# A change to a kernel

A Trainium2 kernel in raw Bass. Each change is traced through the code before it is run; then its result is given, and at the end why.

## The inputs

From the reference program:

~~~python
kernel_name = 'mk_xattn_ffn_d1_seqx_r4_355d5a'
~~~

The reference program's inputs, by name, type and shape:

~~~text
x: float32 [32, 128, 256]
ctx_1024: float32 [32, 128, 256]
L0_xattn_Wq: float32 [256, 256]
L0_xattn_bq: float32 [256]
L0_xattn_Wk: float32 [256, 256]
L0_xattn_bk: float32 [256]
L0_xattn_Wv: float32 [256, 256]
L0_xattn_bv: float32 [256]
L0_xattn_Wo: float32 [256, 256]
L0_xattn_bo: float32 [256]
L0_xattn_alpha: float32 [1, 16, 1, 1]
L0_ffn_Wr: float32 [256, 8]
L0_ffn_W1: float32 [8, 256, 1024]
L0_ffn_b1: float32 [8, 1024]
L0_ffn_W2: float32 [8, 1024, 256]
L0_ffn_b2: float32 [8, 256]
~~~

## The kernel

This version passes the check below. Parts that the changes do not touch are left out, as marked.

~~~python
from contextlib import ExitStack
import numpy as np
import concourse.bass as bass
from concourse import mybir
F32, BF16, F16, I32 = mybir.dt.float32, mybir.dt.bfloat16, mybir.dt.float16, mybir.dt.int32
ALU, ACT, AX = mybir.AluOpType, mybir.ActivationFunctionType, mybir.AxisListType
P = 128
NB, D, NH, DK = 32, 256, 16, 16
NP = NB // 2
T = NB * P
DC = D // P
NE, H = 8, 1024
# ... lines 13 to 15 left out
SLOT = TWO * P
NSLOT = 2 * T // SLOT + NE - 1
REGION = T + SLOT
REC = D + NE + 1
NSPLIT = 3
STRIP = 32
RROWS = NSPLIT * STRIP
VC = 32
X_SCALE = 2.0 ** 11
QK_SCALE = 2.0 ** 12
ONE = 1 << 23
# ... lines 27 to 33 stand in the diff
    "act_tanh": ["th0", "t20", "th1", "t21", "th2", "t22", "th3", "t23"],
    "dve_max": ["tw0", "tm0", "tw1", "tm1", "tw2", "tm2", "tw3", "tm3"],
    "pool_max": ["mh0", "ml0", "mh1", "ml1", "mh2", "ml2", "mh3", "ml3"],
    "pe_turn": ["ta0", "tt0", "ta1", "tt1", "ta2", "tt2", "ta3", "tt3"],
    "act_exp": ["ex00", "ex01", "ex10", "ex11", "ex20", "ex21", "ex30", "ex31"],
    "pe_values": ["pv0", "pv1", "pv2", "pv3"],
    "pe_first0": ["xct0", "qk0", "v0"],
    "pe_first1": ["xct1", "qk1", "v1"],
    "pe_stack0": ["stq0", "stk0"],
    "pe_stack1": ["stq1", "stk1"],
    "dve_second0": ["x10", "lm0ve"],
    "dve_second1": ["x11", "lm1ve"],
# ... lines 46 to 59 stand in the diff
    sems = {}
    def sig(event):
        name = PLACE[event][0] if event in PLACE else event
        if name not in sems:
            sems[name] = ctx.enter_context(nc.semaphore(name))
        return sems[name]
    def at(event, count):
        _, i, m = PLACE.get(event, ("", 0, 1))
        return sig(event), (count - 1) * m + i + 1
    def dma(event, count):
        return sig(event), 16 * count
# ... lines 71 to 75 left out
    xrec_d = nc.dram_tensor("xrec", [NE * REGION + SLOT, REC], I32).ap()
    w2s_d = nc.dram_tensor("w2s", [NE, P, 2 * HC * D], F16).ap()
    def alloc(stack, name, shape, dt):
        return stack.enter_context(nc.sbuf_tensor(name, shape, dt))
    def bank(name, shape, dt):
        return ctx.enter_context(nc.psum_tensor(name, shape, dt))
# ... lines 82 to 88 left out
    acc_cnt = alloc(ctx, "acc_cnt", [P, NE], BF16)
    ebase = alloc(ctx, "ebase", [P, 4, NE], F32)
    cnt_f = alloc(ctx, "cnt_f", [P, NE], F32)
    ones_b = alloc(ctx, "ones_b", [P, P], BF16)
# ... lines 93 to 114 left out
    def turn(what, p):
        return gen[place[what, p] % 3]
# ... lines 117 to 123 left out
    with ExitStack() as a:
# ... lines 125 to 127 left out
        wo_sb = alloc(a, "wo_sb", [P, DC, D], F32)
        wr_sb = alloc(a, "wr_sb", [P, DC, NE], F32)
        bqk = alloc(a, "bqk", [RROWS, 2 * D], F32)
        bqt = alloc(a, "bqt", [RROWS, 2 * D], BF16)
        bqp = alloc(a, "bqp", [RROWS, 2 * D], BF16)
# ... lines 133 to 138 stand in the diff
        arec = alloc(a, "arec", [P, 1], I32)
        escale = alloc(a, "escale", [P, 1], F32)
# ... lines 141 to 154 left out
        wdg = alloc(a, "wdg", [P, P], F32)
        wkk = alloc(a, "wkk", [P, 1], I32)
        wsc = alloc(a, "wsc", [P, 1], I32)
        wcl = alloc(a, "wcl", [P, 1], F32)
        pair = lambda name, shape, dt: [alloc(a, f"{name}{b}", shape, dt) for b in range(2)]
# ... lines 160 to 179 left out
        mhl = pair("mhl", [P, 2, 8], BF16)
        negb = alloc(a, "negb", [P, P], BF16)
        pt = pair("pt", [P, 2, 512], F32)
        osb = alloc(a, "osb", [P, 512], F32)
# ... lines 184 to 190 stand in the diff
        rec = pair("rec", [P, 4, REC], I32)
        r = {k: alloc(a, f"r_{k}", [P, 4, NE], F32)
             for k in ("l", "q", "eq", "v", "oh1", "oh2", "w1", "w2", "pos", "m1", "m2")}
        rs = {k: alloc(a, f"rs_{k}", [P, 4], F32)
              for k in ("l1", "l2", "d", "e", "vm", "sm", "v1", "v2", "pos1", "pos2")}
        hot = alloc(a, "hot", [P, 4, NE], BF16)
        acc2 = alloc(a, "acc2", [P, 4, NE], BF16)
        idx = alloc(a, "idx", [P, 2, 4], I32)
# ... lines 199 to 207 left out
        def sync_program(sp):
            for dst, src in ((wq_sb, wq), (wk_sb, wk), (wv_sb, wv), (wo_sb, wo), (wr_sb, wr)):
                sp.dma_start(dst[:, :, :], src.rearrange("(k q) n -> q k n", q=P)).then_inc(sig("set_w"), 16)
            sp.dma_start(b1r[:, :], b1.rearrange("e (m q) -> (e m) q", q=P)).then_inc(sig("set_w"), 16)
            def load(b, p):
                row = (2 * p + b) * P
                if p:
                    sp.wait_ge(*at(f"xn{b}", p))
                sp.dma_start(xin[b][:, :], x[row:row + P, :]).then_inc(sig(f"ldx{b}"), 16)
                if p >= 2:
                    sp.wait_ge(*at(f"v{b}", p - 1))
# ... lines 219 to 225 stand in the diff
                if p:
                    sp.wait_ge(*at("wlo", p))
                if p < NE:
                    src = w1[p:p + 1, :, :].rearrange("o (k q) h -> q (o k) h", q=P)
                else:
                    src = w2[p - NE:p - NE + 1, :, :].rearrange("o (k q) h -> q (o k) h", q=P)
                sp.dma_start(wl[:, :].rearrange("q (k h) -> q k h", k=DC if p < NE else HC), src).then_inc(sig("ldw"), 16)
            def store_x1(b, p):
                sp.wait_ge(*at(f"x1{b}", p + 1))
                row = (2 * p + b) * P
                sp.dma_start(out[row:row + P, :], x1[b][:, :]).then_inc(sig(f"stx{b}"), 16)
            def flat_rows(p):
                for b in range(2):
                    sp.wait_ge(*at(f"rowk{b}", p + 1))
                    if p:
                        sp.wait_ge(*at(f"su{2 * b + 1}", p))
                    for s in range(NSPLIT):
                        dst = uk[b][RROWS + s:RROWS + s + 1, :].rearrange("o (j k) -> o j k", k=P)
                        sp.dma_start(dst, kbr[b][s * STRIP:s * STRIP + NH, :]).then_inc(sig(f"flat{b}"), 16)
            def store_w2(p):
# ... lines 246 to 270 stand in the diff
                        sp.dma_start(xrec_d[row:row + P, :], padrec[:, :]).then_inc(sig("set_pad"), 16)
                    sp.wait_ge(*at("set_dve", 1))
                    sp.dma_start(out[T:T + P, :], zrow[:, :]).then_inc(sig("set_pad"), 16)
            sp.wait_ge(*at("cnt_i", 1))
            for e in range(0, NE, 2):
                row = sp.value_load(cnt_i[0:1, e:e + 1], min_val=0, max_val=T)
                sp.dma_start(xrec_d[bass.ds(row + e * REGION, SLOT), :].rearrange("(i q) w -> q i w", q=P),
                             padrec[:, :].unsqueeze(1).to_broadcast([P, TWO, REC])).then_inc(sig("pad_sp"), 16)
            sp.wait_ge(*dma("pad_sp", NE // 2))
            for b in range(2):
                sp.wait_ge(*dma(f"stx{b}", NP))
            sp.wait_ge(*dma("stw", NE))
            sp.wait_ge(*dma("set_pad", TWO + 1))
        def tensor_program(pe):
            pe.wait_ge(*at("set_pool", 2))
            pe.wait_ge(*dma("set_w", 6))
            pe.transpose(gen[0][:, 0:NE * HC], b1r[:, :], idf[0:NE * HC, 0:NE * HC]).then_inc(sig("set_bt"), 1)
            pe.wait_ge(*dma("set_v", 5))
# ... lines 289 to 295 left out
            for k in range(DC):
                ins = pe.matmul(gen[1][:, 0:D], bv_wide[:, k, :], wo_sb[:, k, :], start=(k == 0), stop=(k == DC - 1))
# ... lines 298 to 304 stand in the diff
                for k in range(DC):
                    ins = pe.transpose(g[:, k * P:(k + 1) * P], xn[b][:, k * P:(k + 1) * P], idf[:, :])
                ins.then_inc(sig(f"xct{b}"), 1)
            def project(b, p):
# ... lines 309 to 313 left out
                pe.wait_ge(*dma(f"ldc{b}_{p % 2}", p // 2 + 1))
# ... lines 315 to 321 left out
            def rows(p):
                pe.wait_ge(*at("parts", p + 1))
                gb = pe_turn(pe, "rows_t", p)[:, :].bitcast(BF16)
                for b in range(2):
                    for i in range(2):
                        o = (2 * b + i) * P
                        ins = pe.transpose(gb[0:RROWS, o:o + P], ar[:, b, i, :], idb[:, :])
                ins.then_inc(sig("rows_t"), 1)
            def stack(b, p):
# ... lines 331 to 343 left out
            def factors(n, p):
                b, h = divmod(n, 2)
                pe.wait_ge(*at(f"rowq{b}", p + 1))
                pe.wait_ge(*dma(f"flat{b}", NSPLIT * (p + 1)))
# ... lines 348 to 354 left out
            def scores(n, p):
# ... lines 356 to 366 left out
            def turned(n, i, p):
# ... lines 368 to 381 left out
            def values(n, p):
# ... lines 383 to 394 left out
            def heads_back(b, p):
                g = pe_turn(pe, f"ob{b}", p)
                pe.wait_ge(*at("osb", 2 * p + b + 1))
                for q in range(4):
                    ins = pe.transpose(g[:, q * P:(q + 1) * P], osb[:, q * P:(q + 1) * P], idf[:, :])
                ins.then_inc(sig("ob"), 1)
            def turn_on(b, p):
                g = pe_turn(pe, f"oc{b}", p)
                pe.wait_ge(*at("on", 2 * p + b + 1))
                for k in range(DC):
                    ins = pe.transpose(g[:, k * P:(k + 1) * P], on[:, k * P:(k + 1) * P], idf[:, :])
# ... lines 406 to 414 stand in the diff
                pe.wait_ge(*at(f"y{b}", p + 1))
                for k in range(DC):
                    ins = pe.transpose(g[:, k * P:(k + 1) * P], xn2[b][:, k * P:(k + 1) * P], idf[:, :])
                ins.then_inc(sig(f"xu{b}"), 1)
            def logits(b, p):
                g = pe_turn(pe, f"lg{b}", p)
                pe.wait_ge(*at("xue", 2 * p + b + 1))
                for k in range(DC):
                    ins = pe.matmul(g[:, 0:NE], xn2t[:, k, :], wr_sb[:, k, :], start=(k == 0), stop=(k == DC - 1))
                ins.then_inc(sig("lg"), 1)
            def ranks(p):
                g = pe_turn(pe, "rank", p)
                pe.wait_ge(*at("racc", p // 2 + 1))
                pe.matmul(g[:, 0:4 * NE], lstrict[:, :], hot[:, :, :].rearrange("p b e -> p (b e)"), start=True, stop=False)
                pe.matmul(g[:, 0:4 * NE], ones_b[:, :], acc2[:, :, :].rearrange("p b e -> p (b e)"),
                          start=False, stop=True).then_inc(sig("rank"), 1)
            def weight_products(p):
                pe.wait_ge(*dma("ldw", p + 1))
# ... lines 433 to 437 left out
                ins.then_inc(sig("wgr"), 1)
            def weight_sum(p):
                g = pe_turn(pe, "wsum", p)
                pe.wait_ge(*at("wss", p + 1))
# ... lines 442 to 517 stand in the diff
        def scalar_program(act):
            for dst, src, n in ((bqk[:, 0:D], bq, RROWS), (bqk[:, D:2 * D], bk, RROWS), (bv_sb[:, :], bv, P),
                                (bo_sb[:, :], bo, P), (al[:, :], alpha, P)):
                act.dma_start(dst, src.partition_broadcast(n)).then_inc(sig("set_v"), 16)
            act.wait_ge(*at("set_pool", 2))
            for b in range(2):
                for i in range(b == 0, NSPLIT):
                    act.dma_start(uk[b][i * STRIP:(i + 1) * STRIP, :], uk[0][0:STRIP, :]).then_inc(sig("set_uk"), 16)
            act.wait_ge(*at("set_a", 6))
            def x_turned(b, p):
                act.wait_ge(*at(f"xct{b}", p + 1))
                if p:
                    act.wait_ge(*at(f"qk{b}", p))
                act.activation(xct[b][:, :, :], turn(f"xct{b}", p)[:, 0:D].rearrange("p (a t) -> p a t", t=P),
                               ACT.Copy).then_inc(sig(f"xce{b}"), 1)
# ... lines 533 to 553 left out
            def stack(b, p):
                act.wait_ge(*at(f"stq{b}", p + 1))
                if p:
                    act.wait_ge(*at(f"su{2 * b + 1}", p))
                act.activation(qt[b][:, :, :], turn(f"qte{b}", p)[:, 0:2 * P].rearrange("p (j t) -> p j t", t=P),
                               ACT.Copy).then_inc(sig(f"qte{b}"), 1)
                act.wait_ge(*at(f"stk{b}", p + 1))
                act.activation(kt[b][:, :, :, :].rearrange("p k o t -> p (k o t)"), turn(f"kte{b}", p)[:, :],
                               ACT.Copy).then_inc(sig(f"kte{b}"), 1)
            def factors(n, p):
                h = n % 2
                act.wait_ge(*at(f"u{n}", p + 1))
                if n >= 2 or p:
                    act.wait_ge(*at(f"tw{n ^ 2}", p + 1 if n >= 2 else p))
                act.activation(th[h][:, :], u_ps[:, :], ACT.Tanh, scale=0.5).then_inc(sig(f"th{n}"), 1)
                act.wait_ge(*at(f"th{n}", p + 1))
                act.activation(th[h][:, :], th[h][:, :], ACT.Square).then_inc(sig(f"t2{n}"), 1)
            def turned(n, i, p):
                act.wait_ge(*at(f"tt{n}" if i else f"ta{n}", p + 1))
                if n >= 2 or p:
                    act.wait_ge(*at(f"pv{n ^ 2}", p + 1 if n >= 2 else p))
                act.activation(pt[n % 2][:, i, :], turn(f"ex{n}{i}", p)[:, :], ACT.Exp,
                               scale=escale[:, :]).then_inc(sig(f"ex{n}{i}"), 1)
            def heads_out(b, p):
                act.wait_ge(*at(f"pv{2 * b + 1}", p + 1))
                if 2 * p + b:
                    act.wait_ge(*at("ob", 2 * p + b))
                act.activation(osb[:, :], pv_ps[:, :], ACT.Copy).then_inc(sig("osb"), 1)
            def o_turned(b, p):
                act.wait_ge(*at("oc", 2 * p + b + 1))
                if 2 * p + b:
                    act.wait_ge(*at("wo", 2 * p + b))
                act.activation(ot[:, :, :], turn(f"oc{b}", p)[:, 0:D].rearrange("p (k t) -> p k t", t=P),
                               ACT.Copy).then_inc(sig("ote"), 1)
            def record_high(b, p):
                if p >= 4:
                    act.wait_ge(*dma("scat", 8 * (p // 2 - 1)))
                act.wait_ge(*at(f"y{b}", p + 1))
                act.activation(rec[p // 2 % 2][:, 2 * (p % 2) + b, :].bitcast(F16)[:, 0:D], xn2[b][:, :], ACT.Copy).then_inc(sig(f"rh{b}"), 1)
# ... lines 593 to 595 left out
                act.activation(xn2t[:, :, :], turn(f"xu{b}", p)[:, 0:D].rearrange("p (k t) -> p k t", t=P),
                               ACT.Copy).then_inc(sig("xue"), 1)
            def route_exp(p):
                act.wait_ge(*at("rd", p // 2 + 1))
                act.activation(rs["e"][:, :], rs["d"][:, :], ACT.Exp).then_inc(sig("re"), 1)
            def weight_high(p):
                act.wait_ge(*at("wsc", p + 1))
                if p > NE:
# ... lines 604 to 659 stand in the diff
                act.dma_start(xrec_d[bass.ds(row + e * REGION, SLOT), :].rearrange("(i q) w -> q i w", q=P),
                              padrec[:, :].unsqueeze(1).to_broadcast([P, TWO, REC])).then_inc(sig("pad_act"), 16)
            act.wait_ge(*dma("pad_act", NE // 2))
        def vector_program(dve):
            steps = 0
            def step(ins):
                nonlocal steps
                steps += 1
                ins.then_inc(sig("own"), 1)
                dve.wait_ge(sig("own"), steps)
# ... lines 670 to 689 left out
            dve.wait_ge(*dma("set_v", 5))
# ... lines 691 to 702 left out
            dve.memset(signs[:, NH:2 * NH], -1.0)
# ... lines 704 to 709 stand in the diff
                row = slice(i * STRIP, i * STRIP + 1)
                dve.tensor_copy(bqt[:, :], bqk[:, :]).then_inc(sig("set_p"), 1)
                dve.wait_ge(*at("set_p", 2 * i + 2))
                dve.tensor_copy(bqp[row, :], bqt[row, :])
                dve.tensor_tensor(bqk[:, :], bqk[:, :], bqt[:, :], ALU.subtract).then_inc(sig("set_p"), 1)
# ... lines 715 to 722 left out
            dve.tensor_reduce(b1ss[:, :], b1q[:, :, :], AX.X, ALU.add).then_inc(sig("set_b"), 1)
# ... lines 724 to 729 stand in the diff
            exponent(b1ss[:, :], kb[:, :])
# ... lines 731 to 742 left out
            def means(b, p):
                dve.wait_ge(*dma(f"ldx{b}", p + 1))
                if p:
                    dve.wait_ge(*at(f"xn{b}", p))
                statistics(xin[b][:, :], b, "ln")
# ... lines 748 to 761 left out
            def logarithms(p):
# ... lines 763 to 769 left out
                if p:
                    dve.wait_ge(*at("rows_t", p))
# ... lines 772 to 780 left out
            def unit_coefficients(p):
# ... lines 782 to 790 left out
            def rows(p):
                gb = turn("rows_t", p)[:, :].bitcast(BF16)
                dve.wait_ge(*at("rows_t", p + 1))
                for b in range(2):
                    if p:
                        dve.wait_ge(*at(f"su{2 * b + 1}", p))
                    dve.tensor_copy(aq[b][0:RROWS, :], gb[0:RROWS, 2 * b * P:(2 * b + 1) * P]).then_inc(sig(f"rowq{b}"), 1)
                    if p:
                        dve.wait_ge(*dma(f"flat{b}", NSPLIT * p))
                    dve.tensor_copy(kbr[b][:, :], gb[0:RROWS, (2 * b + 1) * P:(2 * b + 2) * P]).then_inc(sig(f"rowk{b}"), 1)
            def scores(n, p):
# ... lines 802 to 814 left out
            def heads_back(b, p):
# ... lines 816 to 822 left out
                for h in range(2):
                    ins = dve.tensor_tensor(
                        on[:, h * P:(h + 1) * P].rearrange("p (a j d) -> p a j d", a=4, d=DK),
                        g[:, :, 2 * h:2 * h + 2, 0:DK],
                        rz[:, :, 2 * h:2 * h + 2].unsqueeze(3).to_broadcast([P, 4, 2, DK]), ALU.mult)
# ... lines 828 to 844 stand in the diff
            f = lambda t: r[t][:, :, :]
# ... lines 846 to 852 left out
            def choose(p):
                dve.wait_ge(*at("rl_0", p + 1))
                dve.wait_ge(*at("rl_1", p + 1))
                best("l", 1)
# ... lines 857 to 862 stand in the diff
                step(dve.tensor_scalar(rs["sm"][:, :], rs["e"][:, :], 1.0, None, ALU.add))
                step(dve.reciprocal(rs["v1"][:, :], rs["sm"][:, :]))
                step(dve.tensor_tensor(rs["v2"][:, :], rs["e"][:, :], rs["v1"][:, :], ALU.mult))
                step(dve.tensor_tensor(f("w1"), f("oh1"), wide("v1"), ALU.mult))
                step(dve.tensor_tensor(f("w2"), f("oh2"), wide("v2"), ALU.mult))
                if m >= 2:
                    dve.wait_ge(*dma("scat", 8 * (m - 1)))
                dve.tensor_tensor(rec[m % 2][:, :, :].bitcast(F32)[:, :, D:D + NE], f("w1"), f("w2"), ALU.add)
                for t in range(4):
                    ins = dve.tensor_scalar(rec[m % 2][:, t, D + NE:D + NE + 1], tok[:, :], float(t * P), None, ALU.add)
# ... lines 873 to 885 stand in the diff
                dve.tensor_tensor(f("pos"), turn("rank", p)[:, 0:4 * NE].rearrange("p (b e) -> p b e", e=NE),
                                  ebase[:, :, :], ALU.add).then_inc(sig("rpos"), 1)
                dve.wait_ge(*at("rpos", m + 1))
                step(dve.tensor_tensor(f("m1"), f("oh1"), f("pos"), ALU.mult))
# ... lines 890 to 892 left out
                if m:
                    dve.wait_ge(*dma("scat", 8 * m))
                dve.tensor_copy(idx[:, 0, :], rs["pos1"][:, :])
                dve.tensor_copy(idx[:, 1, :], rs["pos2"][:, :]).then_inc(sig("ridx"), 1)
            def weight_diagonal(p):
                dve.wait_ge(*at("wgr", p + 1))
                dve.tensor_tensor(wdg[:, :], turn("wgr", p)[:, 0:P], idf[:, :], ALU.mult).then_inc(sig("wdg"), 1)
                dve.wait_ge(*at("wdg", p + 1))
                if p:
                    dve.wait_ge(*at("wsum", p))
                dve.tensor_reduce(wss[:, :], wdg[:, :], AX.X, ALU.add).then_inc(sig("wss"), 1)
            def weight_low(p):
                dve.wait_ge(*at("whi", p + 1))
                if p > NE:
                    dve.wait_ge(*dma("stw", p - NE))
                which = 1 if p < NE else 2
                dve.scalar_tensor_tensor(weight_tile(which, p % NE, 1), wl[:, :], wsc[:, :].bitcast(F32),
                                         weight_tile(which, p % NE, 0), ALU.mult, ALU.subtract).then_inc(sig("wlo"), 1)
            def weight_exponent(p):
                dst = k1 if p < NE else k2
                dve.wait_ge(*at("wsum", p + 1))
                dve.tensor_scalar(wcl[:, :], turn("wsum", p)[:, 0:1], 2.0 ** -60, None, ALU.max).then_inc(sig("wcl"), 1)
                dve.wait_ge(*at("wcl", p + 1))
# ... lines 916 to 963 stand in the diff
            dve.tensor_copy(cnt_i[:, :], cnt_f[:, :]).then_inc(sig("cnt_i"), 1)
# ... lines 965 to 985 left out
            dve.tensor_scalar(inv2[:, :], inv2[:, :], 155.0, float(ONE), ALU.subtract, ALU.mult).then_inc(sig("scales"), 1)
        def gpsimd_program(pool):
# ... lines 988 to 1007 left out
            pool.wait_ge(*at("set_dve", 1))
# ... lines 1009 to 1015 stand in the diff
                pool.tensor_tensor(rstd[:, :], var[:, :], mhalf[:, :], ALU.pow).then_inc(sig(f"ln{b}rs"), 1)
# ... lines 1017 to 1021 left out
            def norm_again(b, p):
# ... lines 1023 to 1032 left out
            def split_max(n, p):
                h = n % 2
                pool.wait_ge(*at(f"tm{n}", p + 1))
                if n >= 2 or p:
                    pool.wait_ge(*at(f"tt{n ^ 2}", p + 1 if n >= 2 else p))
# ... lines 1038 to 1048 stand in the diff
                pool.tensor_tensor(row[:, D:2 * D], xn2[b][:, :], row[:, 0:D], ALU.subtract).then_inc(sig(f"rl{b}"), 1)
            def units(p):
                pool.wait_ge(*at("coef", p + 1))
                for b in range(2):
# ... lines 1053 to 1057 left out
                    for odd in range(2):
                        of = lambda t: t.rearrange("p (k g) -> p k g", k=2)
                        ins = pool.tensor_tensor(
                            ku[b][:, :, odd, :, odd, :],
# ... lines 1062 to 1102 stand in the diff
            def _(eng): tensor_program(eng)
            @block.scalar
# ... lines 1105 to 1115 left out
    with ExitStack() as f:
# ... lines 1117 to 1130 left out
        def sync_slots(sp):
            def load(s):
                j = s % U
                if s >= U:
                    sp.wait_ge(*dma(f"add{j}", TWO * (s // U)))
                row = sp.value_load(slot_row[0:1, s:s + 1], min_val=0, max_val=NE * REGION)
                sp.dma_start(rb[j][:, :, :], xrec_d[bass.ds(row, SLOT), :].rearrange("(i q) w -> q i w", q=P)
                             ).then_inc(sig(f"ldrec{j}"), 16)
            sp.wait_ge(*at("tables", 1))
            for s in range(AHEAD):
                load(s)
            for i in range(NE):
                sp.dma_start(w2s[:, i, :, :, :].rearrange("q s k d -> q (s k d)"), w2s_d[i, :, :]).then_inc(sig(f"ldw2_{i}"), 16)
                if i == 0:
                    sp.dma_start(b2s[:, :, :], b2.partition_broadcast(P)).then_inc(sig("ldb2"), 16)
            for s in range(AHEAD, NSLOT):
                load(s)
        def tensor_slots(pe):
            def turn_records(s):
                g = turned_records(s).rearrange("p (a i t) -> p a i t", i=TWO, t=P)
                pe.wait_ge(*dma(f"ldrec{s % U}", s // U + 1))
# ... lines 1152 to 1312 left out
~~~

## The check

Each version is built for the chip and then run in the instruction-level simulator with its race detector on. The run must end, and the outputs must be finite and agree with the reference within bounds. A version can fail by a data race, a semaphore race, a deadlock, NaN or inf, wrong values, a read of memory that it has not written, or a refusal by the build. The simulator fills memory that was never written with NaN and refuses most reads of bytes that still belong to an earlier tile.

## Change 1, to the kernel above

~~~diff
--- before.py
+++ after.py
@@ -27,7 +27,7 @@
 LN2 = float(np.log(2.0))
 CHAINS = {
     "dve_norms": ["mant", "ah", "parts", "coef"],
-    "dve_route": ["rd", "rtok", "racc", "rpos", "ridx"],
+    "dve_route": ["rd", "racc", "rtok", "rpos", "ridx"],
     "dve_split": ["wdg", "wss", "wcl", "wsc"],
     "pe_factors": ["u0", "u1", "u2", "u3"],
     "pe_scores": ["su0", "su1", "su2", "su3"],
@@ -46,14 +46,14 @@
 }
 PLACE = {event: (chain, i, len(events)) for chain, events in CHAINS.items() for i, event in enumerate(events)}
 TURNS = [
-    ("ob1", -2, "on", 1), ("wo0", -2, "x10", None), ("ex00", -1, "ex00", None), ("oc1", -2, "ote", 1),
-    ("ex01", -1, "ex01", None), ("wo1", -2, "x11", None), ("qk0", 0, "qke0", None), ("v0", 0, "ve0", None),
-    ("ex10", -1, "ex10", None), ("xu0", -2, "xue", 0), ("ex11", -1, "ex11", None), ("lg0", -2, "rl_0", None),
-    ("rows_t", 0, "rowk1", None), ("ex20", -1, "ex20", None), ("ex21", -1, "ex21", None), ("xu1", -2, "xue", 1),
-    ("wgr", -1, "wdg", None), ("lg1", -2, "rl_1", None), ("qte0", 0, "qte0", None), ("kte0", 0, "kte0", None),
-    ("xct0", 1, "xce0", None), ("rank", -3, "rpos", None), ("wsum", -1, "wcl", None), ("ex30", -1, "ex30", None),
-    ("ex31", -1, "ex31", None), ("xct1", 1, "xce1", None), ("ob0", -1, "on", 0), ("qte1", 0, "qte1", None),
-    ("kte1", 0, "kte1", None), ("oc0", -1, "ote", 0), ("qk1", 1, "qke1", None), ("v1", 1, "ve1", None),
+    ("oc0", -2, "ote", 0), ("qte1", -1, "qte1", None), ("kte1", -1, "kte1", None), ("wo0", -2, "x10", None),
+    ("ob1", -2, "on", 1), ("qk1", 0, "qke1", None), ("v1", 0, "ve1", None), ("oc1", -2, "ote", 1),
+    ("ex00", -1, "ex00", None), ("wo1", -2, "x11", None), ("ex01", -1, "ex01", None), ("xu0", -2, "xue", 0),
+    ("qk0", 0, "qke0", None), ("v0", 0, "ve0", None), ("ex10", -1, "ex10", None), ("xct0", 1, "xce0", None),
+    ("lg0", -2, "rl_0", None), ("ex11", -1, "ex11", None), ("rows_t", 0, "rowk1", None), ("wgr", -1, "wdg", None),
+    ("xu1", -2, "xue", 1), ("ex20", -1, "ex20", None), ("ex21", -1, "ex21", None), ("xct1", 1, "xce1", None),
+    ("lg1", -2, "rl_1", None), ("rank", -3, "rpos", None), ("qte0", 0, "qte0", None), ("kte0", 0, "kte0", None),
+    ("ex30", -1, "ex30", None), ("ob0", -1, "on", 0), ("wsum", -1, "wcl", None), ("ex31", -1, "ex31", None),
 ]
 def build(nc, ctx, io):
     (x, c, wq, bq, wk, bk, wv, bv, wo, bo, alpha, wr, w1, b1, w2, b2, out) = io
@@ -133,6 +133,8 @@
         bv_sb = alloc(a, "bv_sb", [P, D], F32)
         bv_wide = alloc(a, "bv_wide", [P, DC, P], F32)
         bo_sb = alloc(a, "bo_sb", [P, D], F32)
+        bot = alloc(a, "bot", [RROWS, D], BF16)
+        bop = alloc(a, "bop", [RROWS, D], BF16)
         al = alloc(a, "al", [P, NH], F32)
         amax = alloc(a, "amax", [P, 1], F32)
         abig = alloc(a, "abig", [P, 1], I32)
@@ -184,7 +186,7 @@
         rz = alloc(a, "rz", [P, 4, 4], F32)
         on = alloc(a, "on", [P, D], F32)
         ot = alloc(a, "ot", [P, DC, P], F32)
-        xres, xb = pair("xres", [P, D], F32), pair("xb", [P, D], F32)
+        xres = pair("xres", [P, D], F32)
         x1 = pair("x1", [P, D], F32)
         xn2 = pair("xn2", [P, D], F32)
         xn2t = alloc(a, "xn2t", [P, DC, P], F32)
@@ -219,7 +221,7 @@
                 sp.dma_start(cin[b][:, p % 2, :, :].rearrange("q k t -> q (k t)"), c[row:row + P, :]).then_inc(sig(f"ldc{b}_{p % 2}"), 16)
             def residual(b, p):
                 if p:
-                    sp.wait_ge(*at(f"xb{b}", p))
+                    sp.wait_ge(*at(f"x1{b}", p))
                 row = (2 * p + b) * P
                 sp.dma_start(xres[b][:, :], x[row:row + P, :]).then_inc(sig(f"ldr{b}"), 16)
             def load_weights(p):
@@ -246,25 +248,26 @@
                 sp.wait_ge(*at("wlo", p + 1))
                 sp.dma_start(w2s_d[p - NE:p - NE + 1, :, :].rearrange("o q h -> q (o h)"),
                              wst[:, :, :].rearrange("q s h -> q (s h)")).then_inc(sig("stw"), 16)
-            for it in range(-2, NP + 2):
-                if 0 <= it < NP:
-                    residual(1, it)
-                if 0 <= it - 2 < NP:
-                    store_x1(0, it - 2)
+            for it in range(-3, NP + 1):
                 if 0 <= it + 2 < NP:
-                    load(0, it + 2)
                     load(1, it + 2)
-                if 0 <= it + 1 < NP:
-                    residual(0, it + 1)
                 if 0 <= it < NP:
                     load_weights(it)
+                if NE <= it - 1 < NP:
+                    store_w2(it - 1)
+                if 0 <= it + 3 < NP:
+                    load(0, it + 3)
+                if 0 <= it - 1 < NP:
+                    store_x1(0, it - 1)
+                if 0 <= it < NP:
+                    residual(0, it)
                 if 0 <= it + 1 < NP:
                     flat_rows(it + 1)
                 if 0 <= it - 1 < NP:
                     store_x1(1, it - 1)
-                if NE <= it - 1 < NP:
-                    store_w2(it - 1)
-                if it == -2:
+                if 0 <= it < NP:
+                    residual(1, it)
+                if it == -3:
                     sp.wait_ge(*at("set_pool", 4))
                     for i in range(TWO):
                         row = NE * REGION + i * P
@@ -298,7 +301,6 @@
             ins.then_inc(sig("set_bvo"), 1)
             pe.wait_ge(*dma("set_uk", 2 * NSPLIT - 1))
             pe.wait_ge(*at("set_b", 3))
-            pe.wait_ge(*at("set_bo", 1))
             def norm(b, p):
                 g = pe_turn(pe, f"xct{b}", p)
                 pe.wait_ge(*at(f"xn{b}", p + 1))
@@ -406,9 +408,12 @@
                 ins.then_inc(sig("oc"), 1)
             def project_out(b, p):
                 g = pe_turn(pe, f"wo{b}", p)
+                if p == 0 and b == 0:
+                    pe.wait_ge(*at("set_bo", 2 * NSPLIT + 1))
+                pe.matmul(g[:, 0:D], ones_b[0:RROWS, :], bop[:, :], start=True, stop=False)
                 pe.wait_ge(*at("ote", 2 * p + b + 1))
                 for k in range(DC):
-                    ins = pe.matmul(g[:, 0:D], ot[:, k, :], wo_sb[:, k, :], start=(k == 0), stop=(k == DC - 1))
+                    ins = pe.matmul(g[:, 0:D], ot[:, k, :], wo_sb[:, k, :], start=False, stop=(k == DC - 1))
                 ins.then_inc(sig("wo"), 1)
             def turn_y(b, p):
                 g = pe_turn(pe, f"xu{b}", p)
@@ -442,76 +447,75 @@
                 pe.matmul(g[:, 0:1], ones_f[:, :], wss[:, :], start=True, stop=True).then_inc(sig("wsum"), 1)
             for it in range(-1, NP + 3):
                 if 0 <= it - 2 < NP:
-                    heads_back(1, it - 2)
+                    turn_on(0, it - 2)
+                if 0 <= it - 1 < NP:
+                    factors(1, it - 1)
+                if 0 <= it - 2 < NP:
+                    values(2, it - 2)
+                if 0 <= it - 1 < NP:
+                    stack(1, it - 1)
+                if 0 <= it - 2 < NP:
+                    values(3, it - 2)
                 if 0 <= it - 1 < NP:
                     scores(1, it - 1)
                 if 0 <= it - 2 < NP:
                     project_out(0, it - 2)
-                if 0 <= it - 1 < NP:
-                    turned(0, 0, it - 1)
-                    factors(2, it - 1)
+                    heads_back(1, it - 2)
+                if 0 <= it < NP:
+                    project(1, it)
                 if 0 <= it - 2 < NP:
                     turn_on(1, it - 2)
                 if 0 <= it - 1 < NP:
+                    factors(2, it - 1)
+                    turned(0, 0, it - 1)
+                if 0 <= it - 2 < NP:
+                    project_out(1, it - 2)
+                if 0 <= it - 1 < NP:
                     turned(0, 1, it - 1)
-                    factors(3, it - 1)
                     scores(2, it - 1)
                 if 0 <= it - 2 < NP:
-                    project_out(1, it - 2)
+                    turn_y(0, it - 2)
                 if 0 <= it < NP:
                     project(0, it)
                 if 0 <= it - 1 < NP:
                     turned(1, 0, it - 1)
+                if 0 <= it + 1 < NP:
+                    norm(0, it + 1)
                 if 0 <= it - 2 < NP:
-                    turn_y(0, it - 2)
-                if 0 <= it - 1 < NP:
+                    logits(0, it - 2)
+                if 0 <= it - 1 < NP:
+                    factors(3, it - 1)
                     scores(3, it - 1)
                     turned(1, 1, it - 1)
                     values(0, it - 1)
-                if 0 <= it - 2 < NP:
-                    logits(0, it - 2)
                 if 0 <= it < NP:
                     rows(it)
-                if 0 <= it - 1 < NP:
-                    turned(2, 0, it - 1)
-                    turned(2, 1, it - 1)
-                if 0 <= it - 2 < NP:
-                    turn_y(1, it - 2)
                 if 0 <= it - 1 < NP:
                     weight_products(it - 1)
                     values(1, it - 1)
                 if 0 <= it - 2 < NP:
+                    turn_y(1, it - 2)
+                if 0 <= it - 1 < NP:
+                    turned(2, 0, it - 1)
+                    turned(2, 1, it - 1)
+                if 0 <= it + 1 < NP:
+                    norm(1, it + 1)
+                if 0 <= it < NP:
+                    factors(0, it)
+                if 0 <= it - 2 < NP:
                     logits(1, it - 2)
-                if 0 <= it < NP:
-                    stack(0, it)
-                if 0 <= it + 1 < NP:
-                    norm(0, it + 1)
                 if 0 <= it - 3 < NP and it % 2 == 0:
                     ranks(it - 3)
                 if 0 <= it < NP:
-                    factors(0, it)
-                if 0 <= it - 1 < NP:
+                    stack(0, it)
+                if 0 <= it - 1 < NP:
+                    turned(3, 0, it - 1)
+                    heads_back(0, it - 1)
                     weight_sum(it - 1)
                 if 0 <= it < NP:
                     scores(0, it)
                 if 0 <= it - 1 < NP:
-                    turned(3, 0, it - 1)
                     turned(3, 1, it - 1)
-                if 0 <= it + 1 < NP:
-                    norm(1, it + 1)
-                if 0 <= it - 1 < NP:
-                    values(2, it - 1)
-                if 0 <= it < NP:
-                    factors(1, it)
-                if 0 <= it - 1 < NP:
-                    heads_back(0, it - 1)
-                    values(3, it - 1)
-                if 0 <= it < NP:
-                    stack(1, it)
-                if 0 <= it - 1 < NP:
-                    turn_on(0, it - 1)
-                if 0 <= it + 1 < NP:
-                    project(1, it + 1)
             g = pe_turn(pe, "cnt", 0)
             pe.wait_ge(*at("racc", NP // 2))
             pe.matmul(g[:, 0:NE], ones_b[:, :], acc_cnt[:, :], start=True, stop=True).then_inc(sig("cnt_ps"), 1)
@@ -604,56 +608,58 @@
                     act.wait_ge(*dma("stw", p - NE))
                 act.activation(weight_tile(1 if p < NE else 2, p % NE, 0), wl[:, :], ACT.Identity,
                                scale=wsc[:, :].bitcast(F32)).then_inc(sig("whi"), 1)
-            for it in range(-1, NP + 2):
-                if 0 <= it - 2 < NP:
-                    record_high(1, it - 2)
-                if 0 <= it - 1 < NP:
-                    heads_out(0, it - 1)
-                if 0 <= it < NP:
-                    stack(0, it)
-                if 0 <= it + 1 < NP:
-                    x_turned(0, it + 1)
+            for it in range(-2, NP + 2):
+                if 0 <= it - 1 < NP:
+                    turned(3, 0, it - 1)
                 if 0 <= it < NP:
                     factors(0, it)
                 if 0 <= it - 1 < NP:
-                    turned(3, 0, it - 1)
+                    turned(3, 1, it - 1)
                     weight_high(it - 1)
-                    turned(3, 1, it - 1)
-                if 0 <= it + 1 < NP:
-                    x_turned(1, it + 1)
-                if 0 <= it - 2 < NP and it % 2:
-                    route_exp(it - 2)
+                    o_turned(0, it - 1)
+                    heads_out(1, it - 1)
                 if 0 <= it < NP:
                     stack(1, it)
-                if 0 <= it - 1 < NP:
-                    heads_out(1, it - 1)
-                    o_turned(0, it - 1)
-                if 0 <= it < NP:
                     factors(1, it)
                 if 0 <= it + 1 < NP:
                     squares(1, it + 1)
+                if 0 <= it - 1 < NP:
+                    o_turned(1, it - 1)
+                if 0 <= it + 1 < NP:
                     v_out(1, it + 1)
                 if 0 <= it < NP:
+                    factors(2, it)
                     turned(0, 0, it)
-                    factors(2, it)
-                if 0 <= it - 1 < NP:
-                    o_turned(1, it - 1)
-                if 0 <= it < NP:
-                    factors(3, it)
                     turned(0, 1, it)
+                if 0 <= it - 2 < NP and it % 2:
+                    route_exp(it - 2)
+                if 0 <= it - 1 < NP:
+                    record_high(0, it - 1)
                 if 0 <= it + 1 < NP:
                     squares(0, it + 1)
                     v_out(0, it + 1)
+                if 0 <= it < NP:
+                    turned(1, 0, it)
+                if 0 <= it + 1 < NP:
                     norm_ln(it + 1)
-                if 0 <= it - 1 < NP:
-                    record_high(0, it - 1)
+                if 0 <= it + 2 < NP:
+                    x_turned(0, it + 2)
                 if 0 <= it + 1 < NP:
                     norm_exp(it + 1)
                 if 0 <= it < NP:
-                    turned(1, 0, it)
                     turned(1, 1, it)
+                    factors(3, it)
+                if 0 <= it - 1 < NP:
+                    record_high(1, it - 1)
+                if 0 <= it < NP:
                     turned(2, 0, it)
                     turned(2, 1, it)
+                if 0 <= it + 2 < NP:
+                    x_turned(1, it + 2)
+                if 0 <= it < NP:
+                    heads_out(0, it)
+                if 0 <= it + 1 < NP:
+                    stack(0, it + 1)
             act.wait_ge(*at("cnt_i", 1))
             for e in range(1, NE, 2):
                 row = act.value_load(cnt_i[0:1, e:e + 1], min_val=0, max_val=T)
@@ -704,6 +710,7 @@
             dve.memset(colscale[:, NH:2 * NH], -0.5 * QK_SCALE)
             dve.tensor_scalar(colscale[:, 0:NH], al[:, :], arec[:, :].bitcast(F32), 0.5 * QK_SCALE,
                               ALU.mult, ALU.mult).then_inc(sig("set_a"), 1)
+            dve.memset(bop[:, :], 0.0)
             dve.memset(bqp[:, :], 0.0).then_inc(sig("set_p"), 1)
             dve.wait_ge(*at("set_p", 1))
             for i in range(NSPLIT):
@@ -724,6 +731,15 @@
             dve.wait_ge(*at("set_a", 6))
             dve.wait_ge(*at("set_bvo", 1))
             dve.tensor_tensor(bo_sb[:, :], gen[1][:, 0:D], bo_sb[:, :], ALU.add).then_inc(sig("set_bo"), 1)
+            for i in range(NSPLIT):
+                row = slice(i * STRIP, i * STRIP + 1)
+                dve.wait_ge(*at("set_bo", 2 * i + 1))
+                dve.tensor_copy(bot[:, :], bo_sb[0:RROWS, :]).then_inc(sig("set_bo"), 1)
+                dve.wait_ge(*at("set_bo", 2 * i + 2))
+                ins = dve.tensor_copy(bop[row, :], bot[row, :])
+                if i + 1 < NSPLIT:
+                    ins = dve.tensor_tensor(bo_sb[0:RROWS, :], bo_sb[0:RROWS, :], bot[:, :], ALU.subtract)
+                ins.then_inc(sig("set_bo"), 1)
             dve.wait_ge(*at("set_bs", 1))
             dve.tensor_scalar(b1ss[:, :], pv_ps[:, 0:NE], 2.0 ** -60, None, ALU.max).then_inc(sig("set_b"), 1)
             dve.wait_ge(*at("set_b", 3))
@@ -828,17 +844,17 @@
                 ins.then_inc(sig("on"), 1)
             def residual(b, p):
                 dve.wait_ge(*at("wo", 2 * p + b + 1))
-                dve.wait_ge(*at(f"xb{b}", p + 1))
+                dve.wait_ge(*dma(f"ldr{b}", p + 1))
                 if p:
                     dve.wait_ge(*dma(f"stx{b}", p))
                     dve.wait_ge(*at(f"y{b}", p))
-                dve.tensor_tensor(x1[b][:, :], turn(f"wo{b}", p)[:, 0:D], xb[b][:, :], ALU.add).then_inc(sig(f"x1{b}"), 1)
+                dve.tensor_tensor(x1[b][:, :], turn(f"wo{b}", p)[:, 0:D], xres[b][:, :], ALU.add).then_inc(sig(f"x1{b}"), 1)
                 dve.wait_ge(*at(f"x1{b}", p + 1))
                 statistics(x1[b][:, :], b, "lm")
             def logits(b, p):
                 dve.wait_ge(*at("lg", 2 * p + b + 1))
                 if p >= 2:
-                    dve.wait_ge(*at("racc", p // 2))
+                    dve.wait_ge(*at("rd", p // 2))
                 dve.tensor_scalar(r["l"][:, 2 * (p % 2) + b, :], turn(f"lg{b}", p)[:, 0:NE], 1.0 / X_SCALE, None,
                                   ALU.mult).then_inc(sig(f"rl_{b}"), 1)
             wide = lambda t: rs[t][:, :].unsqueeze(2).to_broadcast([P, 4, NE])
@@ -857,6 +873,15 @@
                 step(dve.scalar_tensor_tensor(f("q"), f("oh1"), -2.0 ** 100, f("l"), ALU.mult, ALU.add))
                 best("q", 2)
                 dve.tensor_tensor(rs["d"][:, :], rs["l2"][:, :], rs["l1"][:, :], ALU.subtract).then_inc(sig("rd"), 1)
+            def counts(p):
+                m = p // 2
+                if m:
+                    dve.wait_ge(*at("rank", m))
+                step(dve.tensor_tensor(hot[:, :, :], f("oh1"), f("oh2"), ALU.add))
+                step(dve.tensor_copy(acc2[:, 0, :], acc_cnt[:, :]))
+                for t in range(1, 4):
+                    step(dve.tensor_tensor(acc2[:, t, :], acc2[:, t - 1, :], hot[:, t - 1, :], ALU.add))
+                dve.tensor_tensor(acc_cnt[:, :], acc2[:, 3, :], hot[:, 3, :], ALU.add).then_inc(sig("racc"), 1)
             def shares(p):
                 m = p // 2
                 dve.wait_ge(*at("re", m + 1))
@@ -873,13 +898,6 @@
                 ins.then_inc(sig("rtok"), 1)
                 dve.wait_ge(*at("rtok", m + 1))
                 step(dve.tensor_scalar(tok[:, :], tok[:, :], float(4 * P), None, ALU.add))
-                if m:
-                    dve.wait_ge(*at("rank", m))
-                step(dve.tensor_tensor(hot[:, :, :], f("oh1"), f("oh2"), ALU.add))
-                step(dve.tensor_copy(acc2[:, 0, :], acc_cnt[:, :]))
-                for t in range(1, 4):
-                    step(dve.tensor_tensor(acc2[:, t, :], acc2[:, t - 1, :], hot[:, t - 1, :], ALU.add))
-                dve.tensor_tensor(acc_cnt[:, :], acc2[:, 3, :], hot[:, 3, :], ALU.add).then_inc(sig("racc"), 1)
             def positions(p):
                 m = p // 2
                 dve.wait_ge(*at("rank", m + 1))
@@ -916,48 +934,50 @@
                 exponent(wcl[:, :], wkk[:, :])
                 dve.tensor_copy(dst[:, p % NE:p % NE + 1], wkk[:, :])
                 dve.tensor_scalar(wsc[:, :], wkk[:, :], -float(ONE), 268.0 * ONE, ALU.mult, ALU.add).then_inc(sig("wsc"), 1)
-            for it in range(-2, NP + 3):
-                if 0 <= it < NP:
-                    logarithms(it)
-                    unit_coefficients(it)
-                if 0 <= it - 2 < NP:
-                    logits(0, it - 2)
-                if 0 <= it < NP:
-                    rows(it)
-                if 0 <= it - 1 < NP:
-                    scores(3, it - 1)
-                    weight_diagonal(it - 1)
-                if 0 <= it - 2 < NP:
-                    logits(1, it - 2)
-                if 0 <= it - 3 < NP and it % 2 == 0:
-                    positions(it - 3)
-                if 0 <= it - 2 < NP and it % 2:
-                    choose(it - 2)
-                if 0 <= it - 1 < NP:
+            for it in range(-3, NP + 2):
+                if 0 <= it - 1 < NP:
+                    heads_back(0, it - 1)
                     weight_exponent(it - 1)
-                if 0 <= it + 2 < NP:
-                    means(0, it + 2)
                 if 0 <= it < NP:
                     scores(0, it)
                 if 0 <= it - 1 < NP:
-                    heads_back(0, it - 1)
                     weight_low(it - 1)
+                    residual(0, it - 1)
+                    heads_back(1, it - 1)
+                if 0 <= it < NP:
+                    scores(1, it)
                 if 0 <= it + 2 < NP:
                     means(1, it + 2)
-                if 0 <= it - 2 < NP and it % 2:
-                    shares(it - 2)
-                if 0 <= it - 1 < NP:
-                    heads_back(1, it - 1)
-                    residual(0, it - 1)
-                if 0 <= it < NP:
-                    scores(1, it)
-                    scores(2, it)
-                if 0 <= it - 1 < NP:
-                    residual(1, it - 1)
                 if 0 <= it + 1 < NP:
                     squares(1, it + 1)
+                if 0 <= it - 1 < NP:
+                    residual(1, it - 1)
+                if 0 <= it < NP:
+                    scores(2, it)
+                if 0 <= it + 1 < NP:
                     squares(0, it + 1)
                     mantissas(it + 1)
+                if 0 <= it - 2 < NP and it % 2:
+                    counts(it - 2)
+                    shares(it - 2)
+                if 0 <= it + 1 < NP:
+                    logarithms(it + 1)
+                if 0 <= it - 1 < NP:
+                    logits(0, it - 1)
+                if 0 <= it + 1 < NP:
+                    unit_coefficients(it + 1)
+                    rows(it + 1)
+                if 0 <= it < NP:
+                    weight_diagonal(it)
+                    scores(3, it)
+                if 0 <= it - 1 < NP:
+                    logits(1, it - 1)
+                if 0 <= it - 2 < NP and it % 2:
+                    positions(it - 2)
+                if 0 <= it + 3 < NP:
+                    means(0, it + 3)
+                if 0 <= it - 1 < NP and it % 2 == 0:
+                    choose(it - 1)
             dve.wait_ge(*at("cnt_ps", 1))
             dve.tensor_copy(cnt_f[:, :], turn("cnt", 0)[:, 0:NE]).then_inc(sig("cnt"), 1)
             dve.wait_ge(*at("cnt", 1))
@@ -1009,7 +1029,6 @@
             pool.tensor_copy(padrec[:, D + NE:D + NE + 1], tok[:, :]).then_inc(sig("set_pool"), 1)
             pool.wait_ge(*at("set_pool", 3))
             pool.iota(tok[:, :], [[0, 1]], base=0, channel_multiplier=1).then_inc(sig("set_pool"), 1)
-            pool.wait_ge(*at("set_bo", 1))
             def norm(b, p):
                 _, mv, var, rstd = norm_bufs["ln"][b]
                 pool.wait_ge(*at(f"ln{b}ve", p + 1))
@@ -1038,11 +1057,6 @@
                 pool.tensor_copy(mhl[h][:, 0, :], tm[h][:, :]).then_inc(sig(f"mh{n}"), 1)
                 pool.wait_ge(*at(f"mh{n}", p + 1))
                 pool.tensor_tensor(mhl[h][:, 1, :], tm[h][:, :], mhl[h][:, 0, :], ALU.subtract).then_inc(sig(f"ml{n}"), 1)
-            def add_bias(b, p):
-                pool.wait_ge(*dma(f"ldr{b}", p + 1))
-                if p:
-                    pool.wait_ge(*at(f"x1{b}", p))
-                pool.tensor_tensor(xb[b][:, :], xres[b][:, :], bo_sb[:, :], ALU.add).then_inc(sig(f"xb{b}"), 1)
             def record_low(b, p):
                 pool.wait_ge(*at(f"rh{b}", p + 1))
                 row = rec[p // 2 % 2][:, 2 * (p % 2) + b, :].bitcast(F16)
@@ -1062,41 +1076,46 @@
                             qk[:, b, NH + odd:2 * NH:2, :].rearrange("p (k g) d -> p k g d", k=2),
                             of(na["coef"][:, b, NH + odd:2 * NH:2]).unsqueeze(3).to_broadcast([P, 2, 4, DK]), ALU.mult)
                 ins.then_inc(sig("unit"), 1)
-            def scatter(p):
+            def scatter(t, i, p):
                 m = p // 2
+                pool.wait_ge(*at("rtok", m + 1))
                 pool.wait_ge(*at("ridx", m + 1))
                 for b in range(2):
                     pool.wait_ge(*at(f"rl{b}", p + 1))
-                for t in range(4):
-                    for i in range(2):
-                        pool.indirect_dma_start(xrec_d[:, :], bass.IndirectOffsetOnAxis(ap=idx[:, i, t:t + 1], axis=0),
-                                                rec[m % 2][:, t, :], None).then_inc(sig("scat"), 16)
+                pool.indirect_dma_start(xrec_d[:, :], bass.IndirectOffsetOnAxis(ap=idx[:, i, t:t + 1], axis=0),
+                                        rec[m % 2][:, t, :], None).then_inc(sig("scat"), 16)
             for it in range(-2, NP + 3):
+                if 0 <= it - 1 < NP:
+                    split_max(1, it - 1)
+                if 0 <= it - 2 < NP:
+                    norm_again(1, it - 2)
+                if 0 <= it - 1 < NP:
+                    split_max(2, it - 1)
+                if 0 <= it < NP:
+                    units(it)
+                if 0 <= it - 2 < NP:
+                    record_low(1, it - 2)
+                if 0 <= it - 1 < NP:
+                    split_max(3, it - 1)
+                if 0 <= it - 3 < NP and it % 2 == 0:
+                    scatter(0, 0, it - 3)
+                    scatter(0, 1, it - 3)
+                    scatter(1, 0, it - 3)
+                    scatter(1, 1, it - 3)
+                    scatter(2, 0, it - 3)
+                    scatter(2, 1, it - 3)
+                    scatter(3, 0, it - 3)
+                    scatter(3, 1, it - 3)
+                if 0 <= it < NP:
+                    split_max(0, it)
+                if 0 <= it + 2 < NP:
+                    norm(0, it + 2)
                 if 0 <= it - 2 < NP:
                     record_low(0, it - 2)
-                    record_low(1, it - 2)
-                if 0 <= it - 1 < NP:
-                    split_max(3, it - 1)
-                if 0 <= it + 2 < NP:
-                    norm(0, it + 2)
-                if 0 <= it < NP:
-                    split_max(0, it)
-                if 0 <= it - 3 < NP and it % 2 == 0:
-                    scatter(it - 3)
                 if 0 <= it - 1 < NP:
                     norm_again(0, it - 1)
-                if 0 <= it < NP:
-                    add_bias(0, it)
-                    split_max(1, it)
                 if 0 <= it + 2 < NP:
                     norm(1, it + 2)
-                if 0 <= it < NP:
-                    split_max(2, it)
-                    add_bias(1, it)
-                if 0 <= it - 1 < NP:
-                    norm_again(1, it - 1)
-                if 0 <= it + 1 < NP:
-                    units(it + 1)
             pool.wait_ge(*dma("scat", 4 * NP))
         with nc.Block() as block:
             @block.tensor
~~~

### Trace

1. The hunks, in diff order.
 - `dve_route` becomes rd, racc, rtok, rpos, ridx.
 - `TURNS` is reordered over the three `gen` banks.
 - `bot` and `bop` (96 x 256 BF16) are added and pair `xb` goes.
 - SP `residual` waits `x1{b}` in place of `xb{b}`, and the SP loop is reordered.
 - PE drops its early `set_bo` wait. `project_out` opens its group with a `bop` matmul. The PE loop is reordered.
 - ACT loop is reordered.
 - DVE splits `bo_sb` into `bop`, adds `xres` directly, `logits` waits `rd`, `counts` leaves `shares`, and its loop is reordered.
 - Pool drops its `set_bo` wait and `add_bias`. `scatter` takes (t, i) and waits `rtok`. The Pool loop is reordered.

2. Route chain. `choose(p)` runs at DVE it=p+1 (p odd), then `counts`, `shares` and `positions` at it=p+2. The increments fall as rd, racc, rtok, rpos, ridx, giving values 5m+1 to 5m+5, which match `at`. In the last trip, m=7, `choose(15)` is at it=16 and `counts(15)` opens it=17 directly. Is `oh2` then complete? `best` is left out, but `step(dve.scalar_tensor_tensor(f("q"), f("oh1"), ...` reads `oh1` straight after `best("l", 1)`, so `best` must fence its result. `hot` and `acc2` are guarded by `dve.wait_ge(*at("rank", m))`.

3. `logits` now waits `rd` rather than `racc`. Is `r["l"]` still read after rd? rd rides the subtraction of l1 and l2, and the later functions read oh1, oh2, e and pos. Closed.

4. `TURNS` against PE order. PE trip `it` issues oc0, qte1/kte1, wo0, ob1, qk1/v1, oc1, ex00, wo1, ex01, xu0, qk0/v0, ex10, xct0, lg0, ex11, rows_t, wgr, xu1, ex20, ex21, xct1, lg1, rank, qte0/kte0, ex30, ob0, wsum, ex31. Offsets and order equal the list's 32 entries.

5. Bias split counts. The `bo_sb` add gives set_bo=1. Trip i=0 waits 1, copies to 2, waits 2, subtracts to 3. Trip i=1 reaches 5. In trip i=2 the copy makes 6 and the `bop` copy makes 7. PE waits `2 * NSPLIT + 1` = 7. `bop` is zeroed before the `set_p` increment, and `dve.wait_ge(*at("set_p", 1))` follows. The rows are 0, 32 and 64, and the other rows stay zero, so no NaN enters. Three bf16 parts carry the fp32 bias.

6. `project_out`. The operands are lhsT `ones_b[0:RROWS, :]` (96 x 128) and rhs `bop` (96 x 256), giving 128 x 256 fp32, within one bank. `start=True` sits on that matmul alone and the fp32 matmuls follow with `start=False`. By the Trainium skill's PSUM page, the first clears the bits and the rest accumulate on them. No other PE write falls inside the group. The line that fills `ones_b` is left out. The old `ranks` read it too, and PE here comes after `set_pool` 2, `set_b` 3 and `set_bo` 7.

7. Removed `set_bo` wait on PE: does `norm(1, 0)` overwrite `gen[1]` while DVE still reads it for `bo_sb`? `norm` waits `xn1`, which Pool raises after `ln1ve`, which comes from DVE `means(1, 0)`. DVE reaches that only after its own wait on `set_bo` 1. The chain orders the read before the transpose. The first turn on `gen[0]` goes through `xn0` in the same way. Pool's removed wait guarded `add_bias`, which is gone.

8. `xres`. DVE waits `ldr{b}`, adds, and increments `x1{b}`. SP reloads only after `x1{b}` reaches p. One load is in flight per semaphore. Printed uses of `xb` are all removed. Space falls: 1024 bytes added, 2048 freed per partition.

9. Deadlock, steady round k (DVE it=k, PE it=k+1). PE oc0(k-1) needs on0, first on DVE. pv2 and pv3(k-1) need ex20 to ex31(k-1), where ACT opens with ex30 and ex31. su1(k) needs ACT `stack(1)`, behind weight_high, o_turned and osb1, and those need wsum, oc0 and pv3, all already issued. v1(k+1) takes the bank of wo0, freed by x10(k-1), which DVE reaches after scores(0). qk0(k+1) takes that of wo1, freed by x11. turned(1,0) takes that of xu0, freed in ACT after record_high(0).

10. Same round, later half. rows_t(k+1) takes the bank of xct0(k+2). ACT `x_turned(0)` follows ex10 and norm_ln, whose `mantissas` precede it on DVE. turned(2,0) needs rowk1, and DVE `rows(k+1)` needs su3(k), issued earlier by PE. ex30 takes the bank of rank, freed by rpos, after logits(1); in trips without rank it takes that of lg1, freed by rl_1. No backward wait appears.

11. SP in that round. `load(1, k+2)` needs xn1(k+1) and v1(k), both old. `load(0, k+3)` needs v0(k+1), which does not depend on it. flat(k+1) needs rowk(k+1), then serves PE u0(k+1) at the round's end. First trips: SP it=-1 blocks at `load(0, 2)` on v0(0), which PE produces at it=0 from records loaded at it=-2. Pool order fits: units(k+1) precede split_max(3, k), as coef(k+1) precedes scores(3, k).

12. Is V overwritten before the delayed `values(2)` and `values(3)`? PE issues values(3, k-1) before project(1, k+1), so `v_out(1, k+1)` comes after them. Values for k come later, which needs two V buffers. The old ACT order also put `v_out(1, it+1)` before turned(0,0,it), so a single buffer could not have worked there. The `v_out` lines are left out.

13. Tails. PE runs to it=18, where ranks(15) falls; ACT's route_exp(15) is at it=17; DVE positions(15) is at it=17; Pool scatter(15) at it=18; SP's last stores at it=16. `scat` ends at 4*NP = 64 DMAs, 8 for each of 8 groups. `idx` rewrite waits `scat` 8*m, which gates the later group, so no partial count of a newer group can satisfy an older wait.

14. Weighing. No fault was found in the printed lines. The riskiest new access is the write to `gen[1]` by `norm(1, 0)` without the removed wait; `pe.wait_ge(*at(f"xn{b}", p + 1))` closes it through Pool and DVE. What remains open is hidden buffer guards under the new order. The forecast is a pass.

Verdict before the run: it passes the check (chance of passing: 82 in 100).

### Result

The version passed the check.

## Why change 1 passed

A near version deadlocked:

~~~text
DeadlockException: Deadlock detected!
simulate(): machine quiescent with 14 timeline(s) still parked — deadlock:
  Core 0: PE waits for SP, SP waits for DVE, DVE waits for PE.
  Core 0: PE is stuck at I-349 (EventSemaphore, just before kernel.py:355): flat0 (Sem126) is 48 and must be >= 96. SP I-11878 (DMACopy, kernel.py:246) would add 16, but comes 2 instructions after I-11875, where SP is stuck; 44 more instructions would add to it.
  Core 0: SP is stuck at I-11875 (DMACopy, kernel.py:226): dve_second0 (Sem158) is 0 and must be >= 1. DVE I-7639 (TensorTensor, kernel.py:851) would 
~~~

From that version to this one:

~~~diff
--- before.py
+++ after.py
@@ -256,16 +256,16 @@
                 if NE <= it - 1 < NP:
                     store_w2(it - 1)
-                if 0 <= it < NP:
-                    residual(1, it)
                 if 0 <= it + 3 < NP:
                     load(0, it + 3)
-                if 0 <= it + 1 < NP:
-                    residual(0, it + 1)
                 if 0 <= it - 1 < NP:
                     store_x1(0, it - 1)
+                if 0 <= it < NP:
+                    residual(0, it)
                 if 0 <= it + 1 < NP:
                     flat_rows(it + 1)
                 if 0 <= it - 1 < NP:
                     store_x1(1, it - 1)
+                if 0 <= it < NP:
+                    residual(1, it)
                 if it == -3:
                     sp.wait_ge(*at("set_pool", 4))
~~~

The place most easily broken is the SP queue's order around `flat_rows(it + 1)`. `residual` for p = 1 now waits `sp.wait_ge(*at(f"x1{b}", p))`, so on b = 0 it needs `x10` of pair 0. DVE makes that only after `wo0` of pair 0, which PE issues in `project_out(0, it - 2)` at it = 2.

The near version had `residual(0, it + 1)` ahead of `flat_rows(it + 1)`. At SP it = 0, SP therefore stopped on `x10` ("dve_second0 (Sem158) is 0 and must be >= 1") with pair 1's flat copies queued behind. PE's `factors(0, it)` at it = 1 waits `NSPLIT * (p + 1)` = 6 DMAs, or 96. The message shows flat0 at 48, which is pair 0's three copies. The message has DVE waiting for PE, which completes the cycle. By the printed orders DVE does not get as far as the wait for `wo0`: its `heads_back(0, 0)` and `scores(0, 1)` at it = 1 come first, and PE issues its parts of both after the `factors(0, 1)` where it is stuck.

Here `residual(0, it)` asks at it = 0 for pair 0, with no wait, so the flat copies of pair 1 go out. In later trips it waits the same `x10` count as `store_x1(0, it - 1)` just before it. At it = 1 that is `x10` of pair 0, whose `project_out` PE issues at it = 2 before `factors(0, 2)`. The rule comes from the code and the message: an in-order queue must not wait on something that depends on work behind it in that queue.

On a chip. No chip run of this version is shown, and a pass in the simulator leaves that open.

The trace in hindsight. The forecast was right, but the deciding place was not examined. Step 11 traced SP and wrote "flat(k+1) needs rowk(k+1)", leaving out the `x10` waits of `store_x1(0, k-1)` and `residual(0, k)` that SP must clear first. Step 8 checked `x1{b}` only as a guard on the buffer, not as a place where SP stops.

Step 11 is false in "from records loaded at it=-2": `load(0, it + 3)` loads pair 0 of b = 0 at it = -3.

Step 12 rested on an inference about left-out `v_out` lines, step 2 on the left-out `best`, and step 6 on the left-out fill of `ones_b`. The pass shows no fault from these in the simulator run.

To carry over. When a reorder or a changed wait touches an in-order DMA-issuing queue, list every wait ahead of each copy a compute engine needs, and check in the first trips that none depends on that engine getting past the wait for this copy.
